# A change to a kernel

A Trainium2 kernel in Tile. Each change is traced through the code before it is run; then its result is given, and at the end why.

## The inputs

From the reference program:

~~~python
kernel_name = 'mk_gnn_ffn_d2_gnn_r8_2027c5'
~~~

The reference program's inputs, by name, type and shape:

~~~text
x: float32 [1250, 512]
src: int32 [41250]
dst: int32 [41250]
L0_gnn_wc: float32 [512, 512]
L0_gnn_wn: float32 [512, 512]
L0_gnn_bias: float32 [512]
L0_ffn_ln_g: float32 [512]
L0_ffn_ln_b: float32 [512]
L0_ffn_Wq: float32 [512, 512]
L0_ffn_Wk: float32 [512, 512]
L0_ffn_Wv: float32 [512, 512]
L0_ffn_Wo: float32 [512, 512]
L0_ffn_qn_g: float32 [64]
L0_ffn_kn_g: float32 [64]
L0_ffn_gate_W: float32 [512, 8]
L0_ffn_gate_b: float32 [8]
L0_ffn_W1: float32 [8, 512, 256]
L0_ffn_b1: float32 [8, 256]
L0_ffn_W2: float32 [8, 256, 512]
L0_ffn_b2: float32 [8, 512]
L1_gnn_W_self: float32 [512, 512]
L1_gnn_W_neigh: float32 [512, 512]
L1_gnn_bias: float32 [512]
L1_gnn_gamma: float32 [512]
L1_gnn_beta: float32 [512]
L1_ffn_pos_w: float32 [512, 1, 3]
L1_ffn_pos_b: float32 [512]
L1_ffn_qkv_w: float32 [1536, 512]
L1_ffn_qkv_b: float32 [1536]
L1_ffn_wo_w: float32 [512, 512]
L1_ffn_wo_b: float32 [512]
~~~

## The kernel

This version passes the check below. Parts that the changes do not touch are left out, as marked.

~~~python
from contextlib import ExitStack
import concourse.bass as bass
import concourse.tile as tile
from concourse import bass_isa, mybir
from concourse._compat import with_exitstack
from concourse.bass import ds
from concourse.masks import make_identity
F32 = mybir.dt.float32
F16 = mybir.dt.float16
BF16 = mybir.dt.bfloat16
F32R = mybir.dt.float32r
U16 = mybir.dt.uint16
# ... lines 13 to 16 left out
N = 1250
P = 125
T = N // P
D = 512
K = D // 128
H = 8
# ... lines 23 to 26 left out
NCK = NE // P
# ... lines 28 to 31 left out
WIN = 28
BACK = 12
BANK = 50
# ... lines 35 to 40 left out
def tile_general(ctx: ExitStack, tc: tile.TileContext, a: dict, out: bass.AP):
    nc = tc.nc
    PSUM = bass.MemoryType.PSUM
    const = ctx.enter_context(tc.tile_pool(name="const", bufs=1))
    keep = ctx.enter_context(tc.tile_pool(name="keep", bufs=1))
    wpool = ctx.enter_context(tc.tile_pool(name="wpool", bufs=3))
    work = ctx.enter_context(tc.tile_pool(name="work", bufs=2))
# ... lines 48 to 70 left out
    atf_pool = tc.tile_pool(name="atf", bufs=1)
    atf = atf_pool.__enter__()
    AT = atf.tile([P, T, N], F32, name="AT")
    with (
        tc.tile_pool(name="edges", bufs=1) as ix,
        tc.tile_pool(name="onehot", bufs=4) as oh,
        tc.tile_pool(name="ps_adj", bufs=2, space=PSUM) as ps_adj,
    ):
# ... lines 79 to 111 left out
        causal = const.tile([P, P], F32, name="causal")
        nc.gpsimd.memset(causal, 0.0)
        nc.gpsimd.affine_select(
            out=causal, in_=causal, compare_op=ALU.is_ge, fill=LOWEST, base=0,
# ... lines 116 to 139 left out
        nc.vector.tensor_scalar(below, low, float(P), d_min, op0=ALU.add, op1=ALU.is_gt)
# ... lines 141 to 155 left out
        for m in range(T):
            begin = nc.values_load(limits[0:1, 0, m : m + 1], min_val=0, max_val=NCK - GC)
            end = nc.values_load(limits[0:1, 1, m : m + 1], min_val=0, max_val=NCK)
# ... lines 159 to 162 left out
            with tc.For_i(begin, end, GC) as c_any:
# ... lines 164 to 179 left out
    psum = ctx.enter_context(tc.tile_pool(name="psum", bufs=3, space=PSUM))
    def ps_mm():
        return psum.tile([128, 512], F32, tag="mm", name="ps_mm")
    def ps_tp():
        return psum.tile([128, 512], F32, tag="tp", name="ps_tp", bufs=2)
    def ps_o():
        return psum.tile([128, 512], F32, tag="o", name="ps_o", bufs=2)
    def ps_sm():
        return psum.tile([128, 512], F32, tag="sm", name="ps_sm", bufs=1)
# ... lines 189 to 199 left out
        ps = ps_tp()
# ... lines 201 to 206 left out
    with tc.tile_pool(name="g0", bufs=1) as g0:
# ... lines 208 to 217 left out
        for t in range(T):
            cnt = ps_sm()
# ... lines 220 to 225 left out
            agg = ps_o()
# ... lines 227 to 252 left out
    def attend(scores, values, finish):
        steps = [(i, h) for i in range(T) for h in range(H)]
        made = {steps[0]: scores(*steps[0])}
        for n, (i, h) in enumerate(steps):
            if n + 1 < len(steps):
                made[steps[n + 1]] = scores(*steps[n + 1])
# ... lines 259 to 263 left out
    y_pool = tc.tile_pool(name="y0", bufs=1)
    y0 = y_pool.__enter__()
    yT = y0.tile([128, K, N], F32, name="yT")
    with tc.tile_pool(name="qkv0", bufs=1) as qkv0:
# ... lines 268 to 300 left out
        with tc.tile_pool(name="att0", bufs=2) as at0:
            row_state = {}
            def scores0(i, h):
                if h == 0:
                    sums = work.tile([P, H], F32, name="sums")
                    row_state[i] = (ps_o(), sums)
                sums = row_state[i][1]
                j, b = h // 2, h % 2 * DH
                n = (i + 1) * P
                s = at0.tile([P, N], F32, name="s")
                for t0 in range(0, i + 1, 4):
                    t1 = min(t0 + 4, i + 1)
                    ps = ps_mm()
                    nc.tensor.matmul(ps[:P, : (t1 - t0) * P], qT[b : b + DH, j, span(i, i + 1)],
                                     kT[b : b + DH, j, span(t0, t1)], start=True, stop=True)
                    if t1 == i + 1:
                        if t1 - 1 > t0:
                            nc.scalar.copy(s[:, span(t0, i)], ps[:P, : (i - t0) * P])
                        nc.vector.tensor_add(s[:, span(i, i + 1)], ps[:P, span(i - t0, i - t0 + 1)], causal)
                    else:
                        nc.scalar.copy(s[:, span(t0, t1)], ps[:P, : (t1 - t0) * P])
                nm = at0.tile([P, 1], F32, name="nm")
                nc.vector.tensor_reduce(nm, s[:, :n], AX.X, ALU.max, negate=True)
                nc.scalar.activation(s[:, :n], s[:, :n], AF.Exp, bias=nm, accum_out=sums[:, h : h + 1])
                return s
            def values0(i, h, probs):
                weighted_values(row_state[i][0], h, probs, V, i + 1, at0)
            def finish0(i):
                oT = attention_out(*row_state.pop(i), i)
                ps = ps_sm()
# ... lines 331 to 335 left out
            attend(scores0, values0, finish0)
    with tc.tile_pool(name="moe", bufs=2) as moe:
        gate = moe.tile([P, T, E], F32, name="gate", bufs=1)
        for t in range(T):
            ps = ps_sm()
# ... lines 341 to 355 left out
            ps = ps_o()
            nc.tensor.matmul(ps[:P], gT, b2, start=True, stop=True)
            nc.vector.tensor_add(X[:, t, :], X[:, t, :], ps[:P])
        for e in range(E):
# ... lines 360 to 377 left out
            for t in range(T):
                ps = ps_o()
# ... lines 380 to 385 left out
    with tc.tile_pool(name="g1", bufs=1) as g1, tc.tile_pool(name="adj", bufs=2) as adj:
# ... lines 387 to 396 left out
        for t in range(T):
# ... lines 398 to 411 left out
            agg = ps_o()
# ... lines 413 to 424 left out
    with tc.tile_pool(name="qkv1", bufs=1) as qkv1:
# ... lines 426 to 428 left out
        with tc.tile_pool(name="conv", bufs=1) as conv:
# ... lines 430 to 461 left out
        with tc.tile_pool(name="att1", bufs=2) as at1:
            row_state = {}
            def scores1(i, h):
                if h == 0:
                    sums = work.tile([P, H], F32, name="sums")
                    row_state[i] = (ps_o(), sums)
# ... lines 468 to 489 left out
            def finish1(i):
                oT = attention_out(*row_state.pop(i), i)
                ps = ps_sm()
# ... lines 493 to 504 left out
def tile_usual(ctx: ExitStack, tc: tile.TileContext, a: dict, out: bass.AP):
    nc = tc.nc
    PSUM = bass.MemoryType.PSUM
    def pool(name, bufs, side="right"):
        p = tc.tile_pool(name=name, bufs=bufs, side=side, reuse_waits="tile")
        return p, p.__enter__()
    def close(*pools):
        for p in pools:
            p.__exit__(None, None, None)
# ... lines 514 to 562 left out
    g0_pool, g0 = pool("g0", 1, "left")
# ... lines 564 to 598 left out
    ident_b = const.tile([128, 128], BF16, name="ident_b")
    nc.gpsimd.tensor_copy(ident_b, ident)
    causal = const.tile([P, P], BF16, name="causal")
    nc.gpsimd.memset(causal, 0.0)
    nc.gpsimd.affine_select(
        out=causal, in_=causal, compare_op=ALU.is_ge, fill=LOWEST, base=0,
# ... lines 605 to 624 left out
    psum_pool = tc.tile_pool(name="psum", bufs=3, space=PSUM, reuse_waits="tile")
    manual = tc.manual_schedule()
    manual.__enter__()
    oh_pool, oh = pool("onehot", 3)
    g0t_pool, g0t = pool("g0t", 3)
    with (
        tc.tile_pool(name="ps_adj", bufs=4, space=PSUM) as ps_adj,
        tc.tile_pool(name="ps_g0", bufs=3, space=PSUM) as ps_g0,
    ):
        def one_hots(r):
            c = slice(r * ROUND, (r + 1) * ROUND)
            hots = []
            for name, n, wanted in (("L", 128, loc_s), ("R", WIN * T, key)):
                hot = oh.tile([P, ROUND, n], F16, name=name)
                shape = [P, ROUND, n // 2, 2]
                nc.vector.tensor_tensor(hot.rearrange("p q (j i) -> p q j i", i=2),
                                        ids[:, None, :n].rearrange("p q (j i) -> p q j i", i=2).to_broadcast(shape),
                                        wanted[:, c, None, :].to_broadcast(shape), ALU.is_equal)
                hots.append(hot)
            return hots
        def clear_banks(r):
            for b in sorted({b for q in range(ROUND) for b in touched.get(r * ROUND + q, ())} - opened):
                opened.add(b)
                banks[b] = ps_adj.tile([128, BANK * T], F32, name="bank")
                nc.scalar.copy(banks[b], zero)
        def counts(r, L, R):
            for q in range(ROUND):
                c = r * ROUND + q
                w0 = first_dst(c)
                for b in touched[c]:
                    d0, d1 = max(w0, b * BANK), min(w0 + WIN, (b + 1) * BANK)
                    nc.tensor.matmul(banks[b][:, (d0 - b * BANK) * T : (d1 - b * BANK) * T], L[:, q, :],
                                     R[:, q, (d0 - w0) * T : (d1 - w0) * T], start=False, stop=(c == final[b]),
                                     skip_group_check=True)
        def keep_counts(r):
            for b in sorted(banks):
                if final[b] < (r + 1) * ROUND:
                    got = banks.pop(b)[:P].rearrange("p (d s) -> p s d", s=T)
                    nc.scalar.copy(CT[:, :, b * BANK : (b + 1) * BANK], got)
        def node_stats(t):
            mv, rs = stats(g0t, X[:, t, :])
            hs[t] = (mv, rs)
        def node_norm(t):
            mv, rs = hs[t]
            hs[t] = g0t.tile([P, D], F32, name="h0", bufs=2)
            nc.vector.tensor_scalar(hs[t], X[:, t, :], mv[:, 0:1], rs, op0=ALU.subtract, op1=ALU.mult)
        def node_turn(t):
            ps = ps_g0.tile([128, 512], F32, tag="tp", name="ps_tp0", bufs=1)
            h = hs.pop(t)
            for k in range(K):
                nc.tensor.transpose(ps[:, k * P : (k + 1) * P], h[:, k * 128 : (k + 1) * 128], ident[:P, :P])
            hTs[t] = g0t.tile([128, K, P], F32, name="hT0")
            nc.scalar.copy(hTs[t], ps[:, : K * P].rearrange("p (k n) -> p k n", k=K))
        def node_product(t, w):
            ps = ps_g0.tile([128, 512], F32, tag="mm", name="ps_mm0")
            for k in range(K):
                nc.tensor.matmul(ps[:P], hTs[t][:, k, :], w[:, k, :], start=(k == 0), stop=(k == K - 1))
            return ps[:P]
        def node_near(t):
            ps = node_product(t, w_n)
            late.append(lambda: split(nb_hi[:, t, :], nb_lo[:, t, :], ps))
        def node_own(t):
            ps = node_product(t, w_c)
            late.append(lambda: nc.vector.tensor_add(X[:, t, :], X[:, t, :], ps))
        steps0 = (node_stats, node_norm, node_turn, node_near, node_own)
        order = sorted((1.0 + 2.85 * t + (0.0, 1.0, 1.5, 2.5, 3.8)[i], i, t) for t in range(T) for i in range(5))
        late, banks, touched, hs, hTs = [], {}, {}, {}, {}
        for c in range(NCK):
            for b in range(N // BANK):
                if max(first_dst(c), b * BANK) < min(first_dst(c) + WIN, (b + 1) * BANK):
                    touched.setdefault(c, []).append(b)
        final = {b: max(c for c in touched if b in touched[c]) for b in range(N // BANK)}
        rounds = NCK // ROUND
        opened = set()
        clear_banks(0)
        made = {0: one_hots(0), 1: one_hots(1)}
        for r in range(rounds):
            if r + 2 < rounds:
                made[r + 2] = one_hots(r + 2)
            while late:
                late.pop(0)()
            clear_banks(r + 1)
            counts(r, *made.pop(r))
            keep_counts(r)
            while order and (order[0][0] <= r or r == rounds - 1):
                _, i, t = order.pop(0)
                steps0[i](t)
        while late:
# ... lines 713 to 726 stand in the diff
            nc.tensor.transpose(ps[:, k * P : (k + 1) * P], x[:, k * 128 : (k + 1) * 128], ident[:P, :P])
        return ps[:, : K * P].rearrange("p (k n) -> p k n", k=K)
    def product(ps, xT, t, w):
        for k in range(K):
            nc.tensor.matmul(ps, xT[:, k, span(t, t + 1)], w[:, k, :], start=(k == 0), stop=(k == K - 1))
    def summed(ps, ad):
        for n, (t, part) in enumerate((t, part) for t in range(T) for part in (nb_hi, nb_lo)):
            nc.tensor.matmul(ps, ad[:, t, :], part[:, t, :], start=(n == 0), stop=(n == 2 * T - 1))
    w_k = load_w(a["Wk"], "w_k")
    w_v = load_w(a["Wv"], "w_v")
    y_pool, y0 = pool("y0", 1)
    qT = yT = y0.tile([128, K, N], F32, name="yT")
    stacks_pool, stacks_p = pool("stacks", 3)
    work_pool, work = pool("work", 2)
    adj_pool, adj = pool("adj", 2)
    nc.vector.memset(deg, 0.0)
    ads, cnts, hs, hTs = {}, {}, {}, {}
    def adj_turn(t):
        if t >= T:
            return
        ads[t] = adj.tile([P, T, P], F32R, name="ad")
        for h in range(2):
            ps = ps_tp(F16)
            for d in range(5):
                nc.tensor.transpose(ps[:P, d * 128 : d * 128 + P], CT[:, t, span(5 * h + d, 5 * h + d + 1)], ident16[:P, :P])
            nc.scalar.copy(ads[t][:, 5 * h : 5 * h + 5, :],
                           ps[:P, : 5 * 128].rearrange("p (t n) -> p t n", n=128)[:, :, :P])
        junk = adj.tile([P, N], F16, name="junk", bufs=1)
        cnts[t] = adj.tile([P, 1], F32, name="cnt")
        nc.scalar.activation(junk, CT[:, t, :], AF.Identity, accum_out=cnts[t])
    def adj_sum(t):
        nc.gpsimd.tensor_add(X[:, t, :], X[:, t, :], bias0)
        rc = cnts.pop(t)
        nc.vector.tensor_scalar(rc, rc, 1.0, None, op0=ALU.max)
        nc.vector.reciprocal(rc, rc)
        part = adj.tile([P, T], F32, name="part")
        ad = ads.pop(t)
        nc.vector.tensor_reduce(part, ad.bitcast(F32), AX.X, ALU.add)
        nc.vector.tensor_add(deg, deg, part)
        agg = ps_o()
        summed(agg[:P], ad)
        nc.vector.scalar_tensor_tensor(X[:, t, :], agg[:P], rc, X[:, t, :], op0=ALU.mult, op1=ALU.add)
    def norm0(t):
        if t >= T:
            return
        hs[t] = work.tile([P, D], F32, name="h")
        norm(hs[t], X[:, t, :])
    def again0(t):
        if t >= T:
            return
        h = hs[t]
        hs[t] = work.tile([P, D], F32, name="u")
        norm(hs[t], h)
    def turn0(t):
        if t >= T:
            return
        hT = work.tile([128, K, P], F32, tag="xT4", name="hT_t")
        ps = transposed(hs.pop(t))
        for k in range(K):
            nc.scalar.activation(hT[:, k, :], ps[:, k, :], AF.Identity,
                                 bias=ln_b[:, k : k + 1], scale=ln_g[:, k : k + 1])
        hTs[t] = hT
    adj_turn(0)
    for t in range(T):
        adj_turn(t + 1)
        adj_sum(t)
        if 2 <= t < 4:
            norm0(t - 2)
# ... lines 795 to 801 stand in the diff
    V = V_all[:P].rearrange("p (t d) -> p t d", t=T)
    kn_gs = const.tile([128, 1], F32, name="kn_gs")
    nc.vector.tensor_scalar(kn_gs, kn_g, float(DH) ** 0.5, None, op0=ALU.mult)
    def project0(t, w):
        ps = ps_mm()
        product(ps[:P], hTs[t], 0, w)
        return ps
    def squares0(ps):
        sq = work.tile([P, D], F32, name="sq")
        nc.scalar.square(sq, ps[:P])
        ss = work.tile([P, H], F32, name="ss")
        nc.vector.tensor_reduce(ss, sq.rearrange("p (h d) -> p h d", h=H), AX.X, ALU.add)
        nc.vector.tensor_scalar(ss, ss, 1e-12, None, op0=ALU.add)
        nc.vector.reciprocal(ss, ss)
        return ss
    def scaled0(ps, ss):
        xn = work.tile([P, H, DH], F32, tag="heads", name="xn")
        nc.vector.tensor_mul(xn, ps[:P].rearrange("p (h d) -> p h d", h=H),
                             ss[:, :, None].to_broadcast([P, H, DH]))
        return xn
    def keep_q0(t, xn):
        nc.vector.tensor_scalar(qT[:, :, span(t, t + 1)], transposed(xn.rearrange("p h d -> p (h d)")),
                                qn_g, None, op0=ALU.mult)
    def keep_k0(t, ps):
        for a_, (own, other) in enumerate(PAIRS):
            hi, lo = (K2[r, a_::2, span(t, t + 1)] for r in (own, other))
            nc.scalar.activation(hi, ps[own], AF.Copy, scale=kn_gs[own])
            nc.vector.scalar_tensor_tensor(lo, ps[own], kn_gs[own], hi.bitcast(F32),
                                           op0=ALU.mult, op1=ALU.subtract)
    steps = [(i, j) for i in (8, 9, 7, 6, 5, 4, 3, 2, 1, 0) for j in range(K)]
    stacks, score, es, pTs, outs, oTs, sums, rest = {}, {}, {}, {}, {}, {}, {}, []
    def on(n):
        return 0 <= n < len(steps)
    def halves0(n):
        if not on(n):
            return
        i, j = steps[n]
        S = stacks[n] = stacks_p.tile([128, 2, 2, P], F32R, name="stacks")
        for a_, (own, other) in enumerate(PAIRS):
            hi, lo = S[own, 0, a_, :], S[own, 1, a_, :]
            q = qT[own, j, span(i, i + 1)]
            nc.scalar.copy(hi, q)
# ... lines 844 to 849 stand in the diff
        if turned_k is not None:
            keep_k0(t - 1, turned_k)
        if t == T - 1:
            for n in range(3):
                halves0(n)
        norm0(t + 2)
        q_ss = squares0(q)
        turn0(t + 1)
        nc.scalar.sqrt(q_ss, q_ss)
        k = project0(t, w_k)
        qn = scaled0(q, q_ss)
        again0(t + 2)
# ... lines 862 to 867 stand in the diff
        turned_k = transposed(kn.rearrange("p h d -> p (h d)"))
        hTs.pop(t)
    keep_k0(T - 1, turned_k)
    nc.vector.tensor_reduce(edges, deg, AX.X, ALU.add)
    nc.vector.tensor_scalar(deg, deg, 1.0, None, op0=ALU.max)
    nc.vector.reciprocal(deg, deg)
    close(work_pool)
    psum_pool.__exit__(None, None, None)
    experts = {}
    gate_pool, gate_p = pool("gate", 1)
    gate = gate_p.tile([P, T, E], F32, name="gate")
    b2 = gate_p.tile([4 * E, D], F32, name="b2")
# ... lines 880 to 917 stand in the diff
            s = score[n, a_][:, : (steps[n][0] + 1) * P]
            nm = at0.tile([P, 1], F32, tag=f"nm{a_}", name="nm")
            nc.vector.tensor_reduce(nm, s, AX.X, ALU.max, negate=True)
            score[n, a_] = (s, nm)
        def weights0(n, a_):
            if not on(n):
                return
            if a_ == 0:
                sums[n] = at0.tile([P, 2], F32, name="sums0")
            s, nm = score.pop((n, a_))
            e = es[n, a_] = at0.tile([P, N], F32, tag=f"e{a_}", name="e")
            nc.scalar.activation(e[:, : (steps[n][0] + 1) * P], s, AF.Exp, bias=nm, accum_out=sums[n][:, a_ : a_ + 1])
        def sums_over0(n):
            if not on(n):
                return
            nc.vector.reciprocal(sums[n], sums[n])
            rb = at0.tile([P, 2, DH], F32, name="rb0")
            nc.gpsimd.tensor_copy(rb, sums[n][:, :, None].to_broadcast([P, 2, DH]))
            sums[n] = rb.rearrange("p h d -> p (h d)")
        def turns0(n):
            if not on(n):
                return []
            i, j = steps[n]
            pT = pTs[n] = at0.tile([P, 2, T, P], F32, name="pT")
            def turn(m, a_, t0, t1):
                ps = ps_t0.tile([128, 512], F32, tag="t", name="ps_t0")
                for t in range(t0, t1):
                    nc.tensor.transpose(ps[:P, span(t - t0, t - t0 + 1)], es[n, a_][:, span(t, t + 1)], ident[:P, :P])
                dest, got = pT[:, a_, t0:t1, :], ps[:P, : (t1 - t0) * P].rearrange("p (t n) -> p t n", n=P)
                if m in (3, 5):
                    nc.vector.tensor_copy(dest, got)
                else:
                    nc.scalar.copy(dest, got)
            blocks = [(a_, t0) for a_ in range(2) for t0 in range(0, i + 1, 4)]
            return [lambda m=m, a_=a_, t0=t0: turn(m, a_, t0, min(t0 + 4, i + 1)) for m, (a_, t0) in enumerate(blocks)]
        def values0(n, part):
            if not on(n):
                return
            i, j = steps[n]
            if part == 0:
                outs[n] = ps_o0.tile([128, 512], F32, tag="o", name="O")
                nc.tensor.transpose(outs[n][:, 256 : 256 + P], sums.pop(n), ident[:P, :P])
            for t in range((i + 1) * part // 3, (i + 1) * (part + 1) // 3):
                for a_ in range(2):
                    h = 2 * j + a_
                    nc.tensor.matmul(outs[n][a_ * DH : (a_ + 1) * DH, :P], V[:, t, h * DH : (h + 1) * DH],
                                     pTs[n][:, a_, t, :], start=(t == 0), stop=(t == i))
        def fills0(n):
            if n not in FILL:
                return []
            f, t0, t1 = FILL[n]
            w1 = experts[0][0]
            ps = shared[0][:, 1024 : 1024 + (t1 - t0) * P]
            def fill(k):
                nc.tensor.matmul(ps, w1[:, k, f * 128 : (f + 1) * 128], yT[:, k, span(t0, t1)],
                                 start=(k == 0), stop=(k == K - 1))
                if k == K - 1:
                    nc.vector.tensor_copy(part(f, t0, t1), ps)
            return [lambda k=k: fill(k) for k in range(K)]
        def scale0(n):
            if not on(n):
                return
            i, j = steps[n]
            if j == 0:
                oTs[i] = at0.tile([128, K, P], F32, name="oT0")
            R = at0.tile([128, P], F32, name="R0")
            nc.scalar.copy(R, outs[n][:, 256 : 256 + P])
            nc.vector.tensor_mul(oTs[i][:, j, :], outs.pop(n)[:, :P], R)
            if j == K - 1:
                rest.extend((i, f) for f in range(K))
        def project0(ps=None):
            if not rest and not gated:
                return
            if ps is None:
                ps = ps_o0.tile([128, 512], F32, tag="o", name="O")
            i = f = g = None
            if rest:
                i, f = rest.pop(0)
                for k in range(K):
                    nc.tensor.matmul(ps[:, :P], w_o[:, k, f * 128 : (f + 1) * 128], oTs[i][:, k, :],
                                     start=(k == 0), stop=(k == K - 1))
            if gated:
                g = gated.pop(0)
                for k in range(K):
                    nc.tensor.matmul(ps[:P, 128 : 128 + E], yT[:, k, span(g, g + 1)], gate_w[:, k, :],
                                     start=(k == 0), stop=(k == K - 1))
            quarter.append((i, f, g, ps))
        def finish0():
            while quarter:
                i, f, g, ps = quarter.pop(0)
                if f is not None:
                    nc.vector.tensor_copy(yT[:, f, span(i, i + 1)], ps[:, :P])
                if f == K - 1:
# ... lines 1011 to 1020 stand in the diff
            fills = fills0(n)
            def turn(last=False):
                for f in turns if last else turns[:1]:
                    f()
                del turns[: len(turns) if last else 1]
                for f in fills if last else fills[:1]:
                    f()
                del fills[: len(fills) if last else 1]
            largest0(n, 0)
            turn()
            values0(n - 2, 0)
            if len(turns) > 2:
                turn()
            weights0(n, 0)
            largest0(n, 1)
            values0(n - 2, 1)
            if len(turns) > 3:
                turn()
            scores0(n + 1, 0)
            weights0(n, 1)
            if len(turns) > 1:
                turn()
            values0(n - 2, 2)
            sums_over0(n)
            scale0(n - 2)
            if len(turns) > 1:
                turn()
            scores0(n + 1, 1)
            turn(last=True)
            halves0(n + 3)
            project0()
            if n == 2:
                nc.scalar.copy(b2_h, b2)
                nc.vector.tensor_sub(b2.bitcast(F32R), b2, b2_h.bitcast(F32))
                for i in (1, 3):
                    r = slice(i * E, (i + 1) * E)
                    nc.sync.dma_start(b2_h[r, :].bitcast(F32), b2[r, :])
            if n in (8, 16):
# ... lines 1059 to 1070 stand in the diff
        nc.vector.tensor_sub(gate, gate, top[:, :, None].to_broadcast([P, T, E]))
        nc.scalar.activation(gate, gate, AF.Exp)
        nc.vector.tensor_reduce(top, gate, AX.X, ALU.add)
        nc.vector.reciprocal(top, top)
        nc.vector.tensor_mul(gate, gate, top[:, :, None].to_broadcast([P, T, E]))
        halves = moe.tile([P, T, 4, E], F32R, name="halves", bufs=1)
        for i in range(2):
            nc.vector.tensor_copy(halves[:, :, i, :], gate)
        for i in range(2):
            nc.vector.tensor_sub(halves[:, :, 2 + i, :], gate, halves[:, :, i, :].bitcast(F32))
        gT = moe.tile([4 * E, T, P], F32R, name="gT", bufs=1)
        def turn_gate(t0, t1):
            ps = ps_tp()
            for t in range(t0, t1):
                nc.tensor.transpose(ps[: 4 * E, span(t - t0, t - t0 + 1)],
                                    halves[:, t, :, :].rearrange("p i e -> p (i e)").bitcast(F32), ident[:P, :P])
            nc.vector.tensor_copy(gT[:, t0:t1, :], ps[: 4 * E, : (t1 - t0) * P].rearrange("p (t n) -> p t n", n=P))
        def biases(t):
            ps = ps_sm()
            nc.tensor.matmul(ps[:P], gT[:, t, :], b2_h, start=True, stop=True)
            nc.vector.tensor_add(X[:, t, :], X[:, t, :], ps[:P])
        def hidden(e, hid, w1, f, t0, t1):
            n = (t1 - t0) * P
            ps = ps_mm()
            for k in range(K):
                nc.tensor.matmul(ps[:, :n], w1[:, k, f * 128 : (f + 1) * 128], yT[:, k, span(t0, t1)],
                                 start=(k == 0), stop=(k == K - 1))
            c = e * (FF // 128) + f
            nc.scalar.activation(hid[:, f, span(t0, t1)], ps[:, :n], AF.Gelu_apprx_tanh, bias=b1[:, c : c + 1])
        def outputs(e, hid, w2, t):
            ps = ps_o()
            for f in range(FF // 128):
                nc.tensor.matmul(ps[:P], hid[:, f, span(t, t + 1)], w2[:, f, :],
                                 start=(f == 0), stop=(f == FF // 128 - 1))
            nc.vector.scalar_tensor_tensor(X[:, t, :], ps[:P], gate[:, t, e : e + 1], X[:, t, :],
                                           op0=ALU.mult, op1=ALU.add)
        for e in range(E):
            if e + 2 < E:
                experts[e + 2] = load_expert(e + 2)
            elif e + 2 == E:
                w_s = load_w(a["W_self"], "w_s")
            else:
                w_m = load_w(a["W_neigh"], "w_m")
            w1, w2 = experts.pop(e)
            hid = moe.tile([128, FF // 128, N], F32, name="hid")
            late = CHUNKS[1:] + CHUNKS[:1] if e == 0 else CHUNKS
            for f in range(FF // 128):
                for t0, t1 in late:
                    if e == 0 and t0 > 0:
                        nc.scalar.activation(hid[:, f, span(t0, t1)], part(f, t0, t1),
                                             AF.Gelu_apprx_tanh, bias=b1[:, f : f + 1])
                        continue
                    hidden(e, hid, w1, f, t0, t1)
            if e == 0:
                for c in CHUNKS:
                    turn_gate(*c)
            for t in (t for c in late for t in range(*c)):
                outputs(e, hid, w2, t)
                if e == 0:
                    biases(t)
            if e == 0:
                manual.__exit__(None, None, None)
                close(qkv0_pool)
    close(gate_pool, stacks_pool, y_pool)
    rows1_pool, rows1 = pool("rows1", 1)
    bias1 = row(a["bias1"], "bias1", pool=rows1)
    gamma = row(a["gamma"], "gamma", pool=rows1)
    beta1 = row(a["beta"], "beta1", pool=rows1)
    v_b = row(a["v_b"], "v_b", pool=rows1)
    wo_b = row(a["wo_b"], "wo_b", pool=rows1)
    slots_pool, slots = pool("slots", 1)
    xc_pool, xc = pool("xc", 1)
    work_pool, work = pool("work1", 2)
    g1_pool, g1 = pool("g1", 1, "left")
    adj_pool, adj = pool("adj1", 2, "left")
    nb_hi = g1.tile([P, T, D], F32R, name="nb_hi1")
    nb_lo = g1.tile([P, T, D], F32R, name="nb_lo1")
    slot = slots.tile([128, T, D], F32, name="slot")
    hT = slot[:, :, : K * (P + 2)].rearrange("p t (k n) -> p t k n", k=K)
    inT = slot[:, :, : K * P].rearrange("p t (k n) -> p t k n", k=K)
# ... lines 1151 to 1156 left out
        ps = ps_mm()
# ... lines 1158 to 1163 left out
    manual.__enter__()
# ... lines 1165 to 1171 left out
        ps = ps_mm()
# ... lines 1173 to 1175 left out
    def adj_sum1(t):
        aggs[t] = ps_o()
# ... lines 1178 to 1219 left out
    def project1_(t0, t1, w, *fs):
        n = (t1 - t0) * P
        for f in fs:
# ... lines 1223 to 1230 left out
            for i, (own, other) in enumerate(PAIRS):
                hi, lo = (K2[r, 2 * f + i, span(t0, t1)] for r in (own, other))
# ... lines 1233 to 1255 left out
    close(adj_pool, g1_pool, atu_pool)
    qkv1_pool, qkv1 = pool("qkv1", 1, "left")
    qT = qkv1.tile([128, K, N], F32, name="qT1")
    K2 = qkv1.tile([128, H, N], F32R, name="K2")
# ... lines 1260 to 1268 left out
    close(work_pool)
# ... lines 1270 to 1285 left out
    close(xc_pool, slots_pool, rows1_pool, wpool_pool, rows_pool)
    psum_pool.__exit__(None, None, None)
# ... lines 1288 to 1293 left out
    with (
        tc.tile_pool(name="att1", bufs=2, side="right", reuse_waits="tile") as at1,
        tc.tile_pool(name="ps_s1", bufs=1, space=PSUM) as ps_s1,
        tc.tile_pool(name="ps_t1", bufs=1, space=PSUM) as ps_t1,
        tc.tile_pool(name="ps_o1", bufs=1, space=PSUM) as ps_o1,
    ):
        signs = at1.tile([P, T * H], F32, name="signs", bufs=1)
        steps = [(i, j) for i in range(T) for j in range(K)]
        last = len(steps) - 1
        score, found, bests, es, pTs, outs, turned = {}, {}, {}, {}, {}, {}, {}
        def halves1(i, a_):
            if i >= T:
                return
            if a_ == 0:
                stacks[i] = at1.tile([128, 2, H, P], F32R, name="stacks")
            S = stacks[i]
            own, other = PAIRS[a_]
            hi, lo = S[own, 0, a_::2, :], S[own, 1, a_::2, :]
# ... lines 1312 to 1314 left out
            nc.sync.dma_start(S[other, 1, a_::2, :].bitcast(F32), hi.bitcast(F32))
            nc.sync.dma_start(S[other, 0, a_::2, :].bitcast(F32), lo.bitcast(F32))
        def scores1(n, a_, *chunks):
            if n > last:
                return
            i, j = steps[n]
            h = 2 * j + a_
            if (n, a_) not in score:
                score[n, a_] = ps_s1.tile([P, 3 * 512], F32, tag=f"S{a_}", name="S")
            for c in chunks:
                n0, n1 = c * 512, min(c * 512 + 512, N)
                for x in range(2):
                    nc.tensor.matmul(score[n, a_][:, n0:n1], stacks[i][:, x, h, :], K2[:, h, n0:n1],
                                     start=(x == 0), stop=(x == 1))
        def first1(n, a_):
            if n > last:
                return
            i, j = steps[n]
# ... lines 1333 to 1338 left out
            nc.vector.max(out=top[:, 0:8], in_=score[n, a_][:, :N])
# ... lines 1340 to 1343 left out
        def without1(n, a_):
# ... lines 1345 to 1348 left out
            nc.vector.match_replace(out=rest, in_to_replace=top[:, 0:8], in_values=score[n, a_][:, :N],
# ... lines 1350 to 1359 left out
        def weights1(n, a_):
# ... lines 1361 to 1363 left out
            nc.scalar.activation(e, score[n, a_][:, :N], AF.Exp, bias=found[n, a_][0])
            es[n, a_] = e
        def select1(n, a_):
# ... lines 1367 to 1369 left out
            nc.scalar.activation(sg, score.pop((n, a_))[:, :N], AF.Sign, bias=found.pop((n, a_)),
# ... lines 1371 to 1416 left out
        def values1(n, t0, t1):
            if not 0 <= n <= last:
                return
            i, j = steps[n]
# ... lines 1421 to 1429 left out
        def outputs1(n):
            if not 0 <= n <= last:
                return
            i, j = steps[n]
# ... lines 1434 to 1450 left out
        stacks, sums, oTs, ys, projected = {}, {}, {}, {}, []
        with tc.manual_schedule():
# ... lines 1453 to 1455 left out
            for n in range(len(steps) + 3):
# ... lines 1457 to 1469 left out
                if n <= last and c < 2:
                    halves1(steps[n][0] + 1, c)
# ... lines 1472 to 1521 left out
    close(wo_pool, qkv1_pool, keep_pool, const_pool)
# ... lines 1523 to 1577 left out
~~~

## The check

Each version is built for the chip and then run in the instruction-level simulator with its race detector on. The run must end, and the outputs must be finite and agree with the reference within bounds. A version can fail by a data race, a semaphore race, a deadlock, NaN or inf, wrong values, a read of memory that it has not written, or a refusal by the build. The simulator fills memory that was never written with NaN and refuses most reads of bytes that still belong to an earlier tile. Tile gives a tile its slot at its first write; tiles of one tag take their slots in the order in which the code first writes them, while other ready work may be reordered; a deadlock over slots is found when the kernel is built. The race detector takes semaphore waits and drains, with what follows from them, as order. Queue order serves between TensorE's matmuls and transposes, except in the row-tile case below; on another engine it does not order a compute instruction's write after an earlier compute instruction's read, whatever the distance. It also counts as data races, when nothing orders them, two engines on one PSUM bank and 32-partition quadrant, reads included; two matmuls from different row tiles of one tiling mode into one bank and quadrant; and two Pool instructions in which different Q7 cores both read or both write the same 16 partitions, the cores being counted from each operand's start partition. A wait on an engine's compute instruction covers its earlier compute instructions. Most reads of SBUF or PSUM bytes last written under another tensor's name are refused, padding included.

## Change 1, to the kernel above

~~~diff
--- before.py
+++ after.py
@@ -713,14 +713,16 @@
             late.pop(0)()
     close(g0t_pool, oh_pool, ix_pool)
     psum = psum_pool.__enter__()
+    psum_o_pool = tc.tile_pool(name="psum_o", bufs=3, space=PSUM, side="right", reuse_waits="tile")
+    psum_o = psum_o_pool.__enter__()
     def ps_mm():
         return psum.tile([128, 512], F32, tag="mm", name="ps_mm")
     def ps_tp(dtype=F32):
         return psum.tile([128, 512 * 4 // mybir.dt.size(dtype)], dtype, tag="tp", name="ps_tp", bufs=2)
     def ps_o():
-        return psum.tile([128, 512], F32, tag="o", name="ps_o", bufs=2)
+        return psum_o.tile([128, 512], F32, tag="o", name="ps_o", bufs=2)
     def ps_sm():
-        return psum.tile([128, 512], F32, tag="sm", name="ps_sm", bufs=1)
+        return psum_o.tile([128, 512], F32, tag="sm", name="ps_sm", bufs=1)
     def transposed(x):
         ps = ps_tp()
         for k in range(K):
@@ -795,7 +797,7 @@
             again0(t - 2)
         if t == 5:
             turn0(0)
-    close(adj_pool, g0_pool)
+    close(adj_pool, g0_pool, psum_o_pool)
     qkv0_pool, qkv0 = pool("qkv0", 1, "left")
     K2 = qkv0.tile([128, H, N], F32R, name="K2")
     V_all = qkv0.tile([128, T * D], F32, name="V")
@@ -844,6 +846,32 @@
             nc.gpsimd.tensor_sub(lo, q, hi.bitcast(F32))
             nc.sync.dma_start(S[other, 1, a_, :].bitcast(F32), hi.bitcast(F32))
             nc.sync.dma_start(S[other, 0, a_, :].bitcast(F32), lo.bitcast(F32))
+    SMALL = 6 * K
+    FILL = {26: (0, 8, 10), 29: (1, 8, 10), 32: (0, 4, 8), 35: (1, 4, 8)}
+    ps_s0a_pool = tc.tile_pool(name="ps_s0a", bufs=1, space=PSUM, side="right", reuse_waits="tile")
+    ps_s0 = {0: ps_s0a_pool.__enter__()}
+    shared = [None]
+    def scores0(n, a_):
+        if not on(n):
+            return
+        i, j = steps[n]
+        end = (i + 1) * P
+        if n < SMALL:
+            ps = score[n, a_] = ps_s0[a_].tile([128, 3 * 512], F32, name="S")[:P]
+        else:
+            if a_ == 0:
+                shared[0] = ps_s0[n % 2].tile([128, 3 * 512], F32, name="S")
+            ps = score[n, a_] = shared[0][:P, a_ * 512 : a_ * 512 + 512]
+        for n0 in range(0, end, 512):
+            n1 = min(n0 + 512, end)
+            for x in range(2):
+                w = n0 + (n1 - n0 + 1) // 2 * 2
+                nc.tensor.matmul(ps[:, n0:w], stacks[n][:, x, a_, :], K2[:, 2 * j + a_, n0:w],
+                                 start=(x == 0), stop=(x == 1))
+                d0 = max(n0, i * P)
+                if x == 0 and d0 < n1:
+                    nc.tensor.matmul(ps[:, d0:n1], ident_b[:P, :P], causal[:, d0 - i * P : n1 - i * P],
+                                     start=False, stop=False, skip_group_check=True)
     turned_k = None
     for t in range(T):
         q = project0(t, w_q)
@@ -862,6 +890,8 @@
         k_ss = squares0(k)
         nc.scalar.sqrt(k_ss, k_ss)
         keep_q0(t, qn)
+        if t == T - 1:
+            scores0(0, 0)
         v = project0(t, w_v)
         kn = scaled0(k, k_ss)
         nc.scalar.copy(V[:, t, :], v[:P])
@@ -880,38 +910,15 @@
     for i in range(4):
         nc.sync.dma_start(b2[i * E : (i + 1) * E, :], a["b2"])
     b2_h = gate_p.tile([4 * E, D], F32R, name="b2_h")
-    SMALL = 6 * K
-    FILL = {26: (0, 8, 10), 29: (1, 8, 10), 32: (0, 4, 8), 35: (1, 4, 8)}
     parts = [V_all[:, 4 * D + f * 6 * P : 4 * D + (f + 1) * 6 * P] for f in range(2)]
     def part(f, t0, t1):
         return parts[f][:, span(t0 - 4, t1 - 4)]
     with (
         tc.tile_pool(name="att0", bufs=2, side="right", reuse_waits="tile") as at0,
-        tc.tile_pool(name="ps_s0", bufs=1, space=PSUM, reuse_waits="tile") as ps_s0,
+        tc.tile_pool(name="ps_s0b", bufs=1, space=PSUM, reuse_waits="tile") as ps_s0b,
         tc.tile_pool(name="ps_t0", bufs=1, space=PSUM, reuse_waits="tile") as ps_t0,
         tc.tile_pool(name="ps_o0", bufs=1, space=PSUM, reuse_waits="tile") as ps_o0,
     ):
-        def scores0(n, a_):
-            if not on(n):
-                return
-            i, j = steps[n]
-            end = (i + 1) * P
-            if n < SMALL:
-                ps = score[n, a_] = ps_s0.tile([128, 3 * 512], F32, tag=f"S{a_}", name="S")[:P]
-            else:
-                if a_ == 0:
-                    shared[0] = ps_s0.tile([128, 3 * 512], F32, tag=f"S{n % 2}", name="S")
-                ps = score[n, a_] = shared[0][:P, a_ * 512 : a_ * 512 + 512]
-            for n0 in range(0, end, 512):
-                n1 = min(n0 + 512, end)
-                for x in range(2):
-                    w = n0 + (n1 - n0 + 1) // 2 * 2
-                    nc.tensor.matmul(ps[:, n0:w], stacks[n][:, x, a_, :], K2[:, 2 * j + a_, n0:w],
-                                     start=(x == 0), stop=(x == 1))
-                    d0 = max(n0, i * P)
-                    if x == 0 and d0 < n1:
-                        nc.tensor.matmul(ps[:, d0:n1], ident_b[:P, :P], causal[:, d0 - i * P : n1 - i * P],
-                                         start=False, stop=False, skip_group_check=True)
         def largest0(n, a_):
             if not on(n):
                 return
@@ -1011,10 +1018,10 @@
                     gated.append(i)
                 if g is not None:
                     nc.vector.tensor_add(gate[:, g, :], ps[:P, 128 : 128 + E], gate_b)
-        quarter, gated, shared, extra = [], [], [None], []
+        quarter, gated = [], []
+        ps_s0[1] = ps_s0b
         w_o = load_w(a["Wo"], "w_o")
-        for a_ in range(2):
-            scores0(0, a_)
+        scores0(0, 1)
         for n in range(len(steps) + 2):
             finish0()
             turns = turns0(n - 1)
@@ -1059,12 +1066,13 @@
                 experts[n // 8 - 1] = load_expert(n // 8 - 1)
         finish0()
         while rest or gated:
-            S = ps_s0.tile([128, 3 * 512], F32, tag="S0", name="S")
+            S = ps_s0[0].tile([128, 3 * 512], F32, name="S")
             for b in range(3):
                 project0(S[:, b * 512 : b * 512 + 512])
             finish0()
+    close(ps_s0a_pool)
     psum_pool = tc.tile_pool(name="psum_moe", bufs=3, space=PSUM, reuse_waits="tile")
-    psum = psum_pool.__enter__()
+    psum = psum_o = psum_pool.__enter__()
     with tc.tile_pool(name="moe", bufs=2, side="right") as moe:
         top = moe.tile([P, T], F32, name="top", bufs=1)
         nc.vector.tensor_reduce(top, gate, AX.X, ALU.max)
~~~

### Trace

1. The diff, hunk by hunk.
 - Hunk 1: a new PSUM pool `psum_o` (side right) takes over tags "o" (2 buffers) and "sm" (1) from `psum`, which keeps "mm" (3) and "tp" (2).
 - Hunk 2: `psum_o_pool` closes together with `adj_pool` and `g0_pool`.
 - Hunk 3: `SMALL`, `FILL`, `shared`, `scores0` and a pool `ps_s0a` (one three-bank tile) move ahead of the projection loop.
 - Hunk 4: at `t == T - 1`, `scores0(0, 0)` is issued after `keep_q0`, before the last key is made.
 - Hunk 5: `ps_s0` becomes `ps_s0b`; the old `scores0` is removed.
 - Hunk 6: `ps_s0[1] = ps_s0b`; only `scores0(0, 1)` remains before the attention loop; `extra` goes.
 - Hunk 7: the drain loop takes its tile from `ps_s0[0]`, `ps_s0a_pool` is closed, and `psum = psum_o = psum_pool.__enter__()`.

2. PSUM space. The Trainium skill's PSUM page gives 8 banks of 2 KiB per partition. A `[128, 512]` F32 tile is one bank, and the F16 variant has 1024 elements of 2 bytes, again one bank. First phase: "mm" 3 + "tp" 2 = 5 in `psum`; "o" 2 in `psum_o`, since `ps_sm` is not called there; total 7. Projection phase: `psum` 5 + `ps_s0a` 3 * 512 * 4 = 6144 bytes, 3 banks; total 8. Attention: `ps_s0a` 3 + `ps_s0b` 3 + `ps_t0` 1 + `ps_o0` 1 = 8. MoE: `ps_s0a` is closed first, then 3 + 2 + 2 + 1 = 8. The space closes, given that all the tiles named "S" in one pool share a tag. Other tiles in the code are written with a name alone and are recycled that way, for example `hs[t] = work.tile([P, D], F32, name="h")`.

3. Pool order. On the right side `psum_o` opens, closes, and then `ps_s0a` opens; `psum` is the other side's occupant, and is left by `psum_pool.__exit__` before `ps_s0b` is entered. `ps_s0a` outlives the `with` block and closes after it. Each side nests properly.

4. Does anything call `ps_o` or `ps_sm` after `psum_o_pool` closes and before `psum_moe` is bound? `project0(t, w)` uses `ps_mm()`, `transposed` and `turn0` use `ps_tp()`, and `keep_k0` allocates no PSUM. The attention block uses its own pools. Later, `turn_gate`, `biases`, `hidden` and `outputs` go through closures whose `psum` and `psum_o` names have been rebound to the new pool. No call meets a closed pool.

5. Buffer cycling of scores. Before: tag "S0" for `a_ = 0`, "S1" for `a_ = 1`, and `S{n % 2}` from n = 24. Now: `ps_s0[0]` and `ps_s0[1]` with the same indices. At n = 0, `scores0(0, 0)` only needs `ps_s0[0]`, which exists; `ps_s0[1]` is set before `scores0(0, 1)`. The tile for (0, 0) is read by `largest0(0, 0)` and `weights0(0, 0)`, both ahead of `scores0(1, 0)`, the next user of its slot. No slot cycle appears.

6. Operands of the early `scores0(0, 0)`: who has written the stationary side? `steps[0]` is `(8, 0)`, so i = 8, j = 0. `stacks[0]` comes from `halves0(0)`, issued near the top of the t = 9 trip. It reads `qT[own, 0, span(8, 9)]`, written by `keep_q0(8, qn)` in the t = 8 trip. The two DMAs fill the other halves of the stack, and Tile adds the waits. `ident_b` and `causal` were filled at the start. That side is in order.

7. Which columns of `K2` does the early call read, and which are written by then? `end = (8 + 1) * 125 = 1125`.
 - n0 = 0: n1 = 512, w = 0 + 513 // 2 * 2 = 512; columns 0..511.
 - n0 = 512: n1 = 1024, w = 1024; columns 512..1023.
 - n0 = 1024: n1 = 1125, a width of 101; w = 1024 + 102 // 2 * 2 = 1126; columns 1024..1125.

 The last matmul reads `K2[:, 0, 1024:1126]`, one column past row block 8. The width is rounded up to even, so column 1125 is the first column of block 9.

8. Who writes column 1125 of head 0? The writer shown is `keep_k0(t, ps)`, through `K2[r, a_::2, span(t, t + 1)]`, and with P = 125 block t covers 125t to 125t + 124.
 - First trip t = 0: `turned_k` is None, no write.
 - t = 1: `keep_k0(0, turned_k)`, columns 0..124.
 - Middle trip t = 5: `keep_k0(4, ...)`, columns 500..624.
 - Last trip t = 9: `keep_k0(8, ...)`, columns 1000..1124.

 Column 1125 is written only by `keep_k0(T - 1, turned_k)` after the loop. The moved call stands inside trip t = 9, before even `v = project0(t, w_v)` and before `turned_k` for t = 9 exists.

9. Could the scheduler place the read later? The code lies between `manual.__enter__()` and `manual.__exit__`, so issue follows the written order. Even without that, a read written before a write is ordered ahead of it, and the write in `keep_k0(T - 1, ...)` would wait for the read. On every schedule the matmul comes first.

10. Could `K2` have been initialised elsewhere? `K2 = qkv0.tile([128, H, N], F32R, name="K2")` is created just after `close(adj_pool, g0_pool, psum_o_pool)`. The lines from there to the projection loop are printed, and none of them memsets it. The pool `qkv0` is on the left, the side of the `g0` just closed. Head 0's column 1125 lies 4500 bytes into a 40000-byte tile, so those bytes either still belong to an earlier tile of that side or were never written. Both kinds of read are refused.

11. Would it matter that the extra product goes unread? `largest0` and `weights0` slice `: (steps[n][0] + 1) * P`, that is 1125 columns, so score column 1125 never reaches an output. The values would not be disturbed, yet the fault is the operand read itself. In the passing order both calls stood after `keep_k0(T - 1, turned_k)`, so column 1125 held real data.

12. The remaining score calls. `scores0(0, 1)` runs after the loop, so head 1's column 1125 is written by then. Steps 4 to 7 have i = 9: end = 1250, and the last chunk is 226 wide, even, so w = 1250 and stays inside the tile. Only the moved call is exposed.

13. The causal matmul in the moved code. For n0 = 512, d0 = 1000, and it writes columns 1000..1023 from `causal[:, 0:24]`. For n0 = 1024, d0 = 1024, and it writes 1024..1124 from `causal[:, 24:125]`. It runs between the two `x` matmuls with `start=False`, so it accumulates onto the first product in the same bank. These indices are legal.

14. Forecast. Space, pool nesting, slots and closures hold. The deciding fault is the rounded-up column: `w = 1126` makes the early `scores0(0, 0)` read `K2[:, 0, 1125]` before `keep_k0(9)` writes it, on every schedule. The likely report is a read of memory never written or still holding another tile's data; a NaN report on the way is the lesser alternative, if the bytes were blank and the read itself were let through.

Verdict before the run: it reads memory that it has not written, or goes out of bounds (chance of passing: 4 in 100).

### Result

The version read memory that it had not written, or went out of bounds.

~~~text
RuntimeError: Attempt to read data for sbuf tensor K2_1715 (id: 218) accessed memory that's potentially conflicting with
  - nb_hi_77 (line 564, id: 10)
~~~

## Trying a fix

Steps 7, 8 and 10 found it: the early `scores0(0, 0)` reads `K2_1715` (id 218) up to column 1125, which `keep_k0(T - 1, turned_k)` writes only later. Those bytes still belong to `nb_hi_77` (id 10, line 564), of the closed `g0`. A finite filler in that column suffices.

~~~diff
--- before.py
+++ after.py
@@ -805,4 +805,5 @@
     kn_gs = const.tile([128, 1], F32, name="kn_gs")
     nc.vector.tensor_scalar(kn_gs, kn_g, float(DH) ** 0.5, None, op0=ALU.mult)
+    nc.vector.tensor_copy(K2[:, 0, (T - 1) * P : (T - 1) * P + 1], kn_gs)
     def project0(t, w):
         ps = ps_mm()
~~~

The copy fills column 1125 of head 0 on all 128 partitions before the loop, as F32R. Its product is score column 1125, which step 0 never reads, and `keep_k0` for block 9 later overwrites the filler after the early matmul. The early call stays. The risks are an earlier first write of `K2`, which waits for the last uses in `g0`, all issued already, and a second fault in the new PSUM pools that the first one hid. Chance of passing: 84 in 100.

The patched version passed the check.

The run confirms that one filler column lets the early `scores0(0, 0)` stay and that no second fault follows in the check; the patched version was not run on a chip. The patch makes the read legal: column 1125 is written before it is read. The product of the filler is never used, so the outputs are what they would be without it, and the patch only satisfies the check. It gives up no part of the change, but makes the first write of `K2` earlier. That `nb_hi` lies in `g0` was inferred, since line 564 is left out. No other place needs mending.

## Why change 1 failed

The deciding rule is the check's: most reads of bytes last written under another tensor's name are refused, padding included. It applies to the whole operand slice, whether or not its product is used. Before the change, the position of both step 0 score calls after `keep_k0(T - 1, turned_k)` protected the rounded-up column.

On a chip (not run) the stale column would affect only score column 1125, since a matmul gives each output column from its own moving column, and `largest0` and `weights0` slice to 1125 columns. The code and the Trainium skill's TensorE page therefore point to an objection of the checker only.

The trace in hindsight. Steps 7 and 8 hold and decided it. Step 10 left two cases open, an earlier tile's bytes or blank ones; the message settles the first and drops step 14's NaN alternative.

Step 3's "the other side's occupant" is a guess, since the printed `psum_pool` line names no side. Step 2 rests on an assumption that tiles named "S" share a tag. The patched version keeps the same pools and passed, so the build accepted this space and this nesting, though neither the side nor the tag is printed.

To carry over. When a matmul is moved ahead of the last write to its operand, compare the rounded-up slice it reads, not the columns it uses, with the columns written by that point.
